# A change to a kernel

A Trainium2 kernel in raw Bass for eight cores. Each change is traced through the code before it is run; then its result is given, and at the end why.

## The inputs

From the reference program:

~~~python
kernel_name = 'mk_seq_preln_d1_jaxref_1024_c8040d'
def setup_inputs(seed: int = 0):
    np.random.seed(seed)
    _w = jnp.asarray
    def _L0_attn_setup():
        import jax, jax.numpy as jnp
        import numpy as np
        HEAD = 8
        BLOCK = 64
        D_MODEL = 1024
        key = jax.random.key(seed)
        ks = jax.random.split(key, 9)
        d = D_MODEL
        s = 0.02
        return {'src': jax.random.normal(ks[0], (4, 4096, d), dtype=jnp.float32), 'Wq': jax.random.normal(ks[1], (d, d), dtype=jnp.float32) * s, 'bq': jax.random.normal(ks[2], (d,), dtype=jnp.float32) * s, 'Wk': jax.random.normal(ks[3], (d, d), dtype=jnp.float32) * s, 'bk': jax.random.normal(ks[4], (d,), dtype=jnp.float32) * s, 'Wv': jax.random.normal(ks[5], (d, d), dtype=jnp.float32) * s, 'bv': jax.random.normal(ks[6], (d,), dtype=jnp.float32) * s, 'Wo': jax.random.normal(ks[7], (d, d), dtype=jnp.float32) * s, 'bo': jax.random.normal(ks[8], (d,), dtype=jnp.float32) * s}
    _L0_attn_in = _L0_attn_setup()
    def _L0_ffn_setup():
        import jax, jax.numpy as jnp
        import numpy as np
        import math
        BETA = 0.9
        THRESHOLD = 1.0
        NUM_STEPS = 5
        ALPHA = 2.0
        @jax.custom_vjp
        def spike_fn(u):
            return (u > 0).astype(u.dtype)
        def _spike_fwd(u):
            return (spike_fn(u), u)
        def _spike_bwd(u, g):
            s = jnp.pi / 2.0 * ALPHA * u
            return (g * (ALPHA / 2.0) / (1.0 + s * s),)
        spike_fn.defvjp(_spike_fwd, _spike_bwd)
        key = jax.random.key(seed)
        k1, k2, k3 = jax.random.split(key, 3)
        n_embd = 1024
        x = jax.random.normal(k1, (4, 2048, n_embd), dtype=jnp.float32)
        W_fc = jax.random.normal(k2, (4 * n_embd, n_embd), dtype=jnp.float32) / math.sqrt(n_embd)
        W_proj = jax.random.normal(k3, (n_embd, 4 * n_embd), dtype=jnp.float32) / math.sqrt(4 * n_embd)
        return {'x': x, 'W_fc': W_fc, 'W_proj': W_proj}
    _L0_ffn_in = _L0_ffn_setup()
    _d = {
        "L0_attn_src": _L0_attn_in["src"],
        "L0_attn_Wq": _L0_attn_in["Wq"],
        "L0_attn_bq": _L0_attn_in["bq"],
        "L0_attn_Wk": _L0_attn_in["Wk"],
        "L0_attn_bk": _L0_attn_in["bk"],
        "L0_attn_Wv": _L0_attn_in["Wv"],
        "L0_attn_bv": _L0_attn_in["bv"],
        "L0_attn_Wo": _L0_attn_in["Wo"],
        "L0_attn_bo": _L0_attn_in["bo"],
        "L0_ffn_W_fc": _L0_ffn_in["W_fc"],
        "L0_ffn_W_proj": _L0_ffn_in["W_proj"],
    }
    _x0 = _d["L0_attn_src"]
    _d["L0_attn_src"] = jax.random.normal(jax.random.fold_in(jax.random.key(seed), 1), (8, 2048, 1024), dtype=_x0.dtype)
    del _x0
    return _d
~~~

## The kernel

This version passes the check below.

~~~python
from contextlib import ExitStack
import numpy as np
import concourse.bass as bass
import concourse.mybir as mybir
from concourse.bass_utils import run_bass_kernel_spmd
F32 = mybir.dt.float32
BF16 = mybir.dt.bfloat16
ALU = mybir.AluOpType
AX = mybir.AxisListType
ACT = mybir.ActivationFunctionType
T = 2048
D = 1024
F = 4096
DKS = float(128 ** (-0.5))
EPS = 1e-5
BETA = 0.9
THRESHOLD = 1.0
NUM_STEPS = 5
def spikes(y):
    f = np.float32
    mem, total = f(0.0), 0
    for _ in range(NUM_STEPS):
        reset = f(THRESHOLD) if mem - f(THRESHOLD) > 0 else f(0.0)
        mem = f(f(f(BETA) * mem) + y) - reset
        total += bool(mem - f(THRESHOLD) > 0)
    return total
def spike_levels():
    levels = []
    for k in range(1, NUM_STEPS + 1):
        lo, hi = np.float32(0.0), np.float32(4.0)
        while np.nextafter(lo, hi) < hi:
            mid = np.float32((np.float64(lo) + np.float64(hi)) / 2)
            if spikes(mid) >= k:
                hi = mid
            else:
                lo = mid
        levels.append(float(lo))
    return levels
def qk_keys(p, heads=range(8)):
    return [(kind, p, h) for h in heads for kind in "qk"]
def v_keys(p):
    return [("v", p, tt, half) for half in range(2) for tt in range(4)]
EARLY_UP = 21
def block_keys(b):
    if b == -1:
        return qk_keys(0)
    if b == 0:
        return qk_keys(1, range(4)) + v_keys(0) + qk_keys(1, range(4, 8)) + v_keys(1)
    if b < 3:
        return qk_keys(b + 1) + v_keys(b + 1)
    return [("up", 0, fc) for fc in range(EARLY_UP)]
BY_BLOCKS = (0, 3)
FIRST_SCORES = (-1, 10)
def scores_four(b, s):
    if (b, s) == FIRST_SCORES:
        return 0, 0
    return (b, s // 8) if b >= 0 and s in (0, 8) and (b, s) != (0, 0) else None
def softmax_pair(b, s):
    slots = [0, 4, 8, 12 if b == 0 else 11]
    return slots.index(s) if b >= 0 and s in slots else None
def turn_p_pair(b, s):
    slots = [2, 6, 10, 14 if b == 0 else 13] if b in BY_BLOCKS else [5, 9, 14, 17]
    return slots.index(s) if b >= 0 and s in slots else None
def values_four(b, s):
    slots = [16, 24] if b == 0 else [14 if b in BY_BLOCKS else 13, 18]
    return slots.index(s) if b >= 0 and s in slots else None
HALVED = 3
WARM, WARM_ASK, WARM_AGAIN = 30, 7, 6
def main_order():
    keys = []
    for b in range(-1, 4):
        keys += block_keys(b)
        if b >= 0:
            keys += [("o", b, tt, half) for tt in range(4) for half in range(2)]
    keys += [("up", 0, fc) for fc in range(EARLY_UP, 32)]
    for t in range(1, 4):
        keys += [("up", t, fc) for fc in range(32)]
    return {k: n for n, k in enumerate(keys)}
LN_STATS, LN_RSTD, LN_SCALE, LN_BLOCKS = 0, 1, 2, 3
EARLY_TURNS = (8, 11, 13, 15)
def ln_unit(b, s, step):
    if b == -1:
        return 4 + EARLY_TURNS.index(s - step + 3) if s - step + 3 in EARLY_TURNS else None
    first, apart = (13, 4) if b == 0 else (3, 4)
    n, rest = divmod(s - first - step, apart)
    return 4 * (b + 2) + n if b <= 2 and rest == 0 and 0 <= n < 4 else None
def ln_turn(b, s):
    return ln_unit(b, s, 3) if b == -1 else None
BY_DMA = 8
LAST = [(2, 0, 512), (2, 512, 512), (3, 0, 512), (3, 512, 256), (3, 768, 256)]
def turn_order():
    keys = [("x", 0)]
    for b in range(-1, 4):
        for s in range(len(block_keys(b))):
            if (i := ln_turn(b, s)) is not None:
                keys.append(("x", i))
            if b not in BY_BLOCKS and (j := turn_p_pair(b, s)) is not None:
                keys.append(("pt", b, j))
    return {k: n for n, k in enumerate(keys)}
def build_nc():
    nc = bass.Bass("TRN2", target_bir_lowering=False)
    x_h = nc.dram_tensor("x", [T, D], F32, kind="ExternalInput").ap()
    wq_h = nc.dram_tensor("Wq", [8, 128, 1024], F32, kind="ExternalInput").ap()
    wk_h = nc.dram_tensor("Wk", [8, 128, 1024], F32, kind="ExternalInput").ap()
    wv_h = nc.dram_tensor("Wv", [2, 128, 4096], F32, kind="ExternalInput").ap()
    wo_h = nc.dram_tensor("Wo", [128, 8192], F32, kind="ExternalInput").ap()
    bias_h = nc.dram_tensor("bqkv", [128, 24], F32, kind="ExternalInput").ap()
    bo_h = nc.dram_tensor("bo", [D], F32, kind="ExternalInput").ap()
    w1_h = nc.dram_tensor("Wfc", [8, 128, 4096], F32, kind="ExternalInput").ap()
    w2_h = nc.dram_tensor("Wpr", [8, 128, 4096], F32, kind="ExternalInput").ap()
    out_h = nc.dram_tensor("out", [T, D], F32, kind="ExternalOutput").ap()
    x2_h = nc.dram_tensor("x2", [T, D], F32, kind="Internal").ap()
    ctx = ExitStack()
    e = ctx.enter_context
    base = (nc.sbuf_base + 63) // 64 * 64
    def at(name, offset, cols, dtype):
        return nc.alloc_sbuf_tensor_at(name, [128, cols], dtype, offset=base + offset)
    W1A, WQ, WK, WV, WO = 0, 49152, 65536, 81920, 98304
    WORK = 114688
    wq_sb = at("wq_sb", WQ, 8192, BF16)
    wk_sb = at("wk_sb", WK, 8192, BF16)
    wv_sb = at("wv_sb", WV, 8192, BF16)
    wo_sb = at("wo_sb", WO, 8192, BF16)
    xnt = [at(f"xnt_{i}", WORK + 8192 * i, 4096, BF16) for i in range(2)]
    q_sb = at("q_sb", WORK + 16384, 4096, BF16)
    k_sb = at("k_sb", WORK + 24576, 4096, BF16)
    V_AT, ATTN_AT = WORK + 32768, WORK + 40960
    v_sb = at("v_sb", V_AT, 4096, BF16)
    attn_sb = at("attn_sb", ATTN_AT, 4096, BF16)
    p_sb = [at(f"p_sb_{i}", WORK + 57344 + 1024 * i, 512, BF16) for i in range(2)]
    pt_sb = [at(f"pt_sb_{i}", WORK + a, 512, BF16) for i, a in enumerate([59392, 60416, 58368, 96256])]
    bo_sb = at("bo_sb", WORK + 61440, 1024, F32)
    h_sb = [at(f"h_sb_{i}", WORK + 1024 * i, 512, BF16) for i in range(32)]
    xn2t = at("xn2t", WORK + 49152, 4096, BF16)
    blk = [at("blk_0", W1A + 32768, 4096, BF16), at("blk_1", WORK, 4096, BF16),
           at("blk_2", WORK + 57344, 4096, BF16)]
    w1_at = [W1A + 8192 * i for i in range(6)] + [WQ, WQ + 8192]
    w2_at = [WK, WK + 8192, WV, WV + 8192, V_AT, ATTN_AT, WO, WO + 8192]
    w1_sb = [at(f"w1_sb_{i}", a, 4096, BF16) for i, a in enumerate(w1_at)]
    w2_sb = [at(f"w2_sb_{i}", a, 4096, BF16) for i, a in enumerate(w2_at)]
    xs = [at(f"xs_{i}", W1A + 32768 + 4096 * i, 1024, F32) for i in range(4)]
    xl = [at(f"xl_{i}", WORK + 65536 + 4096 * i, 1024, F32) for i in range(2)]
    xr = [at(f"xr_{i}", WORK + 73728 + 4096 * i, 1024, F32) for i in range(4)]
    xn = [at(f"xn_{i}", WORK + 90112 + 2048 * i, 1024, BF16) for i in range(2)]
    e_sb = at("e_sb", WORK + 94208, 512, F32)
    acc_sb = at("acc_sb", WORK + 94208, 1024, BF16)
    SMALL = WORK + 97280
    ident = at("ident", SMALL, 128, BF16)
    bias_sb = at("bias_sb", SMALL + 256, 24, F32)
    bqs_sb = at("bqs_sb", SMALL + 352, 8, F32)
    eps_sb = at("eps_sb", SMALL + 384, 1, F32)
    stat = [at(f"stat_{i}", SMALL + 416 + 64 * i, 12, F32) for i in range(2)]
    mv = [at(f"mv_{i}", SMALL + 544 + 32 * i, 2, F32) for i in range(2)]
    lnv = [at(f"lnv_{i}", SMALL + 608 + 32 * i, 1, F32) for i in range(2)]
    rstd = [at(f"rstd_{i}", SMALL + 672 + 32 * i, 1, F32) for i in range(2)]
    nmax = at("nmax", SMALL + 736, 8, F32)
    ssum = at("ssum", SMALL + 768, 8, F32)
    rsum = at("rsum", SMALL + 800, 8, F32)
    table_sb = at("table_sb", SMALL + 832, 1, F32)
    ps_m = [e(nc.psum_tensor(f"ps_m{i}", [128, 512], F32)) for i in range(3)]
    ps_t = e(nc.psum_tensor("ps_t", [128, 1024], BF16))
    ps_y = [e(nc.psum_tensor(f"ps_y{i}", [128, 1024], F32)) for i in range(2)]
    ps_s = ps_y[0]
    ps_v = ps_y[1]
    ps_x = [None] + [y.bitcast(BF16) for y in (ps_y[0][:, 512:1024], ps_v[:, 0:512], ps_v[:, 512:1024])]
    def sem(name):
        return e(nc.semaphore(name))
    ld_xr = [sem(f"ld_xr{i}") for i in range(4)]
    ld_xs = [sem(f"ld_xs{i}") for i in range(4)]
    ld_xl = [sem(f"ld_xl{i}") for i in range(2)]
    ld_bias, ld_bo, ld_wo = sem("ld_bias"), sem("ld_bo"), sem("ld_wo")
    ld_wq = [sem(f"ld_wq{i}") for i in range(8)]
    ld_wk = [sem(f"ld_wk{i}") for i in range(8)]
    ld_wv = [sem(f"ld_wv{i}") for i in range(2)]
    ld_w1 = [sem(f"ld_w1{i}") for i in range(8)]
    ld_w2 = [sem(f"ld_w2{i}") for i in range(8)]
    st_x2 = [sem(f"st_x2{i}") for i in range(4)]
    st_out = [sem(f"st_out{i}") for i in range(4)]
    st_last = sem("st_last")
    full_m = [sem(f"full_m{i}") for i in range(3)]
    free_m = [sem(f"free_m{i}") for i in range(3)]
    full_t, free_t = sem("full_t"), sem("free_t")
    full_x, free_x = sem("full_x"), sem("free_x")
    ve_blk = sem("ve_blk")
    ld_turn = [sem(f"ld_turn{i}") for i in range(2)]
    full_s, free_s = sem("full_s"), sem("free_s")
    full_v, free_v = sem("full_v"), sem("free_v")
    full_y, free_y = sem("full_y"), sem("free_y")
    ac_ln, ac_rstd, ac_exp = sem("ac_ln"), sem("ac_rstd"), sem("ac_exp")
    ve_var, ve_xn, ve_p, ve_sq = sem("ve_var"), sem("ve_xn"), sem("ve_p"), sem("ve_sq")
    ve_pt = sem("ve_pt")
    ve_bqs, ve_eps, ve_out = sem("ve_bqs"), sem("ve_eps"), sem("ve_out")
    ve_c = sem("ve_c")
    gp_id, ve_zero, pe_warm = sem("gp_id"), sem("ve_zero"), sem("pe_warm")
    main_no = main_order()
    turn_no = turn_order()
    levels = spike_levels()
    def bank(key):
        return ps_m[main_no[key] % 3]
    def filled(key):
        return full_m[main_no[key] % 3], main_no[key] // 3 + 1
    def emptied(key):
        return free_m[main_no[key] % 3], main_no[key] // 3 + 1
    def p_buffer(p, j):
        return p_sb[0 if p in BY_BLOCKS else j % 2]
    def pt_buffer(p, j):
        return pt_sb[j if p in BY_BLOCKS else j % 2]
    def p_turned(p, j):
        if p in BY_BLOCKS:
            return ve_pt, 4 * BY_BLOCKS.index(p) + j + 1
        return free_t, turn_no[("pt", p, j)] + 1
    def scores_at(p, bl):
        return (bl % 2, bl // 2) if p in BY_BLOCKS else (bl // 4, bl % 4)
    def values_bank(h):
        return ps_v if h % 4 < 2 else ps_s
    def last_bank(piece):
        tt, first, n = piece
        return ps_m[0][:, 0:n] if piece == LAST[-1] else ps_y[tt % 2][:, first:first + n]
    def ln_source(i):
        if i < 4:
            return xr[i], (ld_xr[i], 16)
        if i < 8:
            return xs[i - 4], (ld_xs[i - 4], 16)
        return xl[i % 2], (ld_xl[i % 2], 64 * ((i - 8) // 2 + 1))
    def turned(i):
        return (full_x, i) if 1 <= i <= 3 else (full_t, turn_no[("x", i)] + 1)
    def turned_copied(i):
        return (free_x, i) if 1 <= i <= 3 else (free_t, turn_no[("x", i)] + 1)
    def turn_bank(i):
        return ps_x[i] if 1 <= i <= 3 else ps_t[:]
    def ln_tile(n):
        return xnt[n % 2] if n < 4 else xn2t
    def tokens(turned_tile, c, first, n):
        return turned_tile[:].rearrange("p (i c t) -> p i c t", i=4, c=8)[:, first:first + n, c, :]
    def tile_turned(n):
        if n < 2:
            return turned_copied(4 * n + 3)
        return ld_turn[n % 2], 256 * (n // 2)
    def blocks_of(n):
        return blk[0 if n < 4 else 1 if n == 4 else 2]
    def tensor_program(E):
        def turn_free(key):
            if turn_no[key] > 0:
                E.wait_ge(free_t, turn_no[key])
        def turn_x(i):
            E.wait_ge(ve_xn, i + 1)
            if i == 0:
                E.wait_ge(gp_id, 2)
            if i == 0 or i > 3:
                turn_free(("x", i))
            for c in range(8):
                m = E.transpose(turn_bank(i)[:, c * 128:(c + 1) * 128],
                                xn[i % 2][:, c * 128:(c + 1) * 128], ident[:])
            m.then_inc(turned(i)[0], 1)
        def main_free(key):
            if main_no[key] >= 3:
                E.wait_ge(free_m[main_no[key] % 3], main_no[key] // 3)
        def q_or_k(key):
            kind, p, h = key
            w_sb, loaded = (wq_sb, ld_wq) if kind == "q" else (wk_sb, ld_wk)
            if h == 0 and kind == "q":
                E.wait_ge(*tile_turned(p))
            if p == 0:
                E.wait_ge(loaded[h], 16)
            main_free(key)
            for c in range(8):
                k0 = h * 1024 + c * 128
                m = E.matmul(bank(key)[:], w_sb[:, k0:k0 + 128], tokens(xnt[p % 2], c, 0, 4),
                             start=(c == 0), stop=(c == 7))
            m.then_inc(filled(key)[0], 1)
        def q_or_k_half(key, half):
            kind, _, h = key
            w_sb, loaded = (wq_sb, ld_wq) if kind == "q" else (wk_sb, ld_wk)
            if half == 0:
                E.wait_ge(loaded[h], 16)
            if key == ("q", 0, 0):
                E.wait_ge(*turned_copied(2 * half))
                E.wait_ge(*turned_copied(2 * half + 1))
            for c in range(8):
                k0 = h * 1024 + c * 128
                m = E.matmul(bank(key)[:, half * 256:(half + 1) * 256], w_sb[:, k0:k0 + 128],
                             tokens(xnt[0], c, 2 * half, 2), start=(c == 0), stop=(c == 7))
            return m
        def v_group(key):
            _, p, tt, half = key
            if p == 0:
                E.wait_ge(ld_wv[half], 16)
            main_free(key)
            for c in range(8):
                k0 = half * 4096 + c * 512
                m = E.matmul(bank(key)[:],
                             xnt[p % 2][:, tt * 1024 + c * 128:tt * 1024 + (c + 1) * 128],
                             wv_sb[:, k0:k0 + 512], start=(c == 0), stop=(c == 7))
            m.then_inc(filled(key)[0], 1)
        def o_group(key):
            _, p, tt, half = key
            if tt == 0 and half == 0:
                E.wait_ge(free_v, 8 * p + 8)
                if p == 0:
                    E.wait_ge(ld_wo, 16 * 8)
            main_free(key)
            for h in range(8):
                k0 = h * 1024 + half * 512
                m = E.matmul(bank(key)[:], attn_sb[:, h * 512 + tt * 128:h * 512 + (tt + 1) * 128],
                             wo_sb[:, k0:k0 + 512], start=(h == 0), stop=(h == 7))
            m.then_inc(filled(key)[0], 1)
        def up_group(key):
            _, t, fc = key
            if fc == 0:
                E.wait_ge(*tile_turned(4 + t))
            if t == 0 and fc % 4 == 0:
                E.wait_ge(ld_w1[fc // 4], 16 * 4)
            main_free(key)
            for c in range(8):
                k0 = (fc % 4) * 1024 + c * 128
                m = E.matmul(bank(key)[:], w1_sb[fc // 4][:, k0:k0 + 128],
                             tokens(xn2t, c, 0, 4),
                             start=(c == 0), stop=(c == 7))
            m.then_inc(filled(key)[0], 1)
        def main(key):
            if key[0] in "qk":
                q_or_k(key)
            elif key[0] == "v":
                v_group(key)
            elif key[0] == "o":
                o_group(key)
            else:
                up_group(key)
        def scores(p, f):
            if f == 0 and p > 0:
                E.wait_ge(free_v, 8 * p)
            if p + f > 0:
                E.wait_ge(free_s, 4 * p + 2 * f)
            for h in range(4 * f, 4 * f + 4):
                E.wait_ge(*emptied(("q", p, h)))
                E.wait_ge(*emptied(("k", p, h)))
                for bl in sorted(range(8), key=lambda bl: scores_at(p, bl)):
                    half, col = scores_at(p, bl)
                    s0 = (h % 4) * 256 + col * 64
                    m = E.matmul(
                        ps_s[half * 64:half * 64 + 64, s0:s0 + 64],
                        q_sb[:, h * 512 + bl * 64:h * 512 + (bl + 1) * 64],
                        k_sb[:, h * 512 + bl * 64:h * 512 + (bl + 1) * 64],
                        start=True, stop=True)
                if h % 2 == 1:
                    m.then_inc(full_s, 1)
        def turn_p(p, j):
            E.wait_ge(ve_p, 4 * p + j + 1)
            turn_free(("pt", p, j))
            for i in range(4):
                m = E.transpose(ps_t[:, i * 128:(i + 1) * 128],
                                p_buffer(p, j)[:, i * 128:(i + 1) * 128], ident[:])
            m.then_inc(full_t, 1)
        def values(p, f):
            E.wait_ge(*p_turned(p, 2 * f + 1))
            E.wait_ge(*emptied(("v", p, 3, f)))
            if p + f > 0:
                E.wait_ge(free_v, 8 * p + 4 * f)
            E.wait_ge(free_s, 4 * p + 4)
            for h in range(4 * f, 4 * f + 4):
                for bl in range(8):
                    kb = (bl % 2) * 64
                    pt = pt_buffer(p, h // 2)[kb:kb + 64, :]
                    if p in BY_BLOCKS:
                        probs = pt.rearrange("p (b g t) -> p g b t", b=2, g=8)[:, (h % 2) * 4 + bl // 2, :, :]
                    else:
                        p0 = (h % 2) * 256 + (bl % 4) // 2 * 128 + (bl // 4) * 64
                        probs = pt[:, p0:p0 + 64]
                    o0 = (bl % 2) * 512 + (h % 2) * 256 + (bl // 2) * 64
                    v0 = (bl // 2) * 1024 + h * 128
                    m = E.matmul(values_bank(h)[:, o0:o0 + 64], v_sb[kb:kb + 64, v0:v0 + 128],
                                 probs, start=True, stop=True)
                if h % 2 == 1:
                    m.then_inc(full_v, 1)
        def y_free(t, tt):
            n = 4 * t + tt
            if n < 2:
                E.wait_ge(free_v, 32)
            else:
                E.wait_ge(free_y, n - 1)
        def down_step(out, t, tt, fc, first, n):
            if tt == 0 and first == 0:
                E.wait_ge(ve_sq, 32 * t + fc + 1)
                if t == 0 and fc % 4 == 0:
                    E.wait_ge(ld_w2[fc // 4], 16 * 4 if fc < 16 else 16)
            k0 = (fc % 4) * 1024 + first
            return E.matmul(out,
                            h_sb[fc][:, tt * 128:(tt + 1) * 128],
                            w2_sb[fc // 4][:, k0:k0 + n], start=(fc == 0), stop=(fc == 31))
        E.wait_ge(ve_zero, 1)
        for i in range(WARM):
            m = E.matmul(ps_m[2][:], attn_sb[:, 0:128], attn_sb[:, 0:512], start=True, stop=True)
            if i == WARM_ASK:
                m.then_inc(pe_warm, 1)
        turn_x(0)
        turn_x(1)
        for _ in range(WARM_AGAIN):
            E.matmul(ps_m[2][:], attn_sb[:, 0:128], attn_sb[:, 0:512], start=True, stop=True)
        for s, key in enumerate(block_keys(-1)[:HALVED]):
            q_or_k_half(key, 0)
            if s < 2:
                turn_x(2 + s)
        for b in range(-1, 4):
            for s, key in enumerate(block_keys(b)):
                if (i := ln_turn(b, s)) is not None:
                    turn_x(i)
                if b not in BY_BLOCKS and (j := turn_p_pair(b, s)) is not None:
                    turn_p(b, j)
                if (which := scores_four(b, s)) is not None:
                    scores(*which)
                if (f := values_four(b, s)) is not None:
                    values(b, f)
                if b == -1 and s < HALVED:
                    q_or_k_half(key, 1).then_inc(filled(key)[0], 1)
                else:
                    main(key)
            if b >= 0:
                for tt in range(4):
                    for half in range(2):
                        main(("o", b, tt, half))
        for fc in range(EARLY_UP, 32):
            main(("up", 0, fc))
        for t in range(4):
            if t > 0:
                for fc in range(32):
                    main(("up", t, fc))
            for tt in range(4):
                y_free(t, tt)
                if t == 3 and tt >= 2:
                    for piece in (piece for piece in LAST if piece[0] == tt):
                        if piece == LAST[-1]:
                            E.wait_ge(free_m[0], sum(n % 3 == 0 for n in main_no.values()))
                        for fc in range(32):
                            m = down_step(last_bank(piece), t, tt, fc, *piece[1:])
                        m.then_inc(full_y, 1)
                    continue
                for fc in range(32):
                    for half in range(2):
                        m = down_step(ps_y[tt % 2][:, half * 512:(half + 1) * 512],
                                      t, tt, fc, half * 512, 512)
                m.then_inc(full_y, 1)
    def scalar_program(E):
        def ln_rstd(i):
            E.wait_ge(ve_var, i + 1)
            E.activation(lnv[i % 2][:], mv[i % 2][:, 1:2], ACT.Ln,
                         bias=eps_sb[:, 0:1]).then_inc(ac_ln, 1)
            E.wait_ge(ac_ln, i + 1)
            E.activation(rstd[i % 2][:], lnv[i % 2][:], ACT.Exp, scale=-0.5).then_inc(ac_rstd, 1)
        def turn_copy(i):
            E.wait_ge(*turned(i))
            E.copy(ln_tile(i // 4)[:, i % 4 * 1024:(i % 4 + 1) * 1024],
                   turn_bank(i)).then_inc(turned_copied(i)[0], 1)
        def main(key):
            E.wait_ge(*filled(key))
            if key[0] == "q":
                h = key[2]
                if key == ("q", 0, 0):
                    E.wait_ge(ve_bqs, 1)
                    E.wait_ge(ld_bias, 16)
                m = E.activation(q_sb[:, h * 512:(h + 1) * 512], bank(key)[:], ACT.Identity,
                                 bias=bqs_sb[:, h:h + 1], scale=DKS)
            elif key[0] == "k":
                h = key[2]
                m = E.activation(k_sb[:, h * 512:(h + 1) * 512], bank(key)[:], ACT.Identity,
                                 bias=bias_sb[:, 8 + h:9 + h])
            elif key[0] == "v":
                v0 = key[2] * 1024 + key[3] * 512
                m = E.copy(v_sb[:, v0:v0 + 512], bank(key)[:])
            else:
                m = E.activation(h_sb[key[2]][:], bank(key)[:], ACT.Relu)
            m.then_inc(emptied(key)[0], 1)
        def exps(p, j):
            E.wait_ge(free_s, 4 * p + j + 1)
            E.activation(e_sb[:], e_sb[:], ACT.Exp).then_inc(ac_exp, 1)
        def store_x2(p, tt):
            for half in range(2):
                E.wait_ge(*emptied(("o", p, tt, half)))
            j = 4 * p + tt
            E.dma_start(out=x2_h[j * 128:(j + 1) * 128, :], in_=xr[tt][:]).then_inc(st_x2[tt], 16)
        def value_copy(p, h):
            E.wait_ge(full_v, 4 * p + h // 2 + 1)
            src = bass.AP(values_bank(h)[:].tensor, (h % 2) * 256,
                          [[1024, 128], [512, 2], [64, 4], [1, 64]])
            dst = bass.AP(attn_sb[:].tensor, h * 512, [[4096, 128], [64, 2], [128, 4], [1, 64]])
            E.activation(dst, src, ACT.Identity,
                         bias=bias_sb[:, 16 + h:17 + h]).then_inc(free_v, 1)
        E.dma_start(out=bias_sb[:], in_=bias_h).then_inc(ld_bias, 16)
        E.wait_ge(ve_eps, 1)
        E.activation(table_sb[:], eps_sb[:], ACT.Ln)
        ln_rstd(0)
        ln_rstd(1)
        turn_copy(0)
        turn_copy(1)
        ln_rstd(2)
        ln_rstd(3)
        turn_copy(2)
        turn_copy(3)
        for b in range(-1, 4):
            for s, key in enumerate(block_keys(b)):
                if (i := ln_turn(b, s)) is not None:
                    turn_copy(i)
                if (f := values_four(b, s)) is not None:
                    value_copy(b, 4 * f)
                    value_copy(b, 4 * f + 1)
                if (i := ln_unit(b, s, LN_RSTD)) is not None:
                    ln_rstd(i)
                if b < 1 or key[0] != "v":
                    main(key)
                if f is not None:
                    value_copy(b, 4 * f + 2)
                    value_copy(b, 4 * f + 3)
                if (j := softmax_pair(b, s)) is not None:
                    exps(b, j)
            if b >= 0:
                for tt in range(4):
                    store_x2(b, tt)
        for fc in range(EARLY_UP, 32):
            main(("up", 0, fc))
        for t in range(4):
            if t > 0:
                for fc in range(32):
                    main(("up", t, fc))
            if t < 3:
                i = 20 + 4 * t
                for j in range(4):
                    ln_rstd(i + j)
    def vector_program(E):
        steps = 0
        def chained(instruction):
            nonlocal steps
            steps += 1
            instruction.then_inc(ve_c, 1)
            return steps
        def ln_stats(i):
            src, loaded = ln_source(i)
            E.wait_ge(*loaded)
            chained(E.bn_stats(stat[i % 2][:, 0:6], src[:, 0:512]))
            n = chained(E.bn_stats(stat[i % 2][:, 6:12], src[:, 512:1024]))
            E.wait_ge(ve_c, n)
            E.bn_aggr(mv[i % 2][:], stat[i % 2][:]).then_inc(ve_var, 1)
        def ln_scale(i):
            src, _ = ln_source(i)
            E.wait_ge(ac_rstd, i + 1)
            if 2 <= i < BY_DMA + 2:
                E.wait_ge(*turned(i - 2))
            elif i >= BY_DMA + 2:
                E.wait_ge(ve_blk, i - 2 - BY_DMA + 1)
            E.tensor_scalar(xn[i % 2][:], src[:], mv[i % 2][:, 0:1], rstd[i % 2][:, 0:1],
                            ALU.subtract, ALU.mult).then_inc(ve_xn, 1)
        def ln_blocks(i):
            n, u = divmod(i, 4)
            if u == 0 and n in (3, 6, 7):
                E.wait_ge(*tile_turned(n - 1))
            E.wait_ge(ve_xn, i + 1)
            dst = blocks_of(n)[:].rearrange("p (a c u t) -> p c a u t", a=4, c=8, u=4)
            E.transpose(dst[:, :, :, u, :],
                        xn[i % 2][:].rearrange("p (c a t) -> p c a t", c=8, a=4)).then_inc(ve_blk, 1)
        def softmax_shift(p, j):
            s8 = ps_s[:, j % 2 * 512:(j % 2 + 1) * 512].rearrange("p (g k) -> p g k", g=8)
            E.wait_ge(full_s, 4 * p + j + 1)
            c = chained(E.tensor_reduce(nmax[:], s8, AX.X, ALU.max, negate=True))
            E.wait_ge(ve_c, c)
            E.tensor_tensor(e_sb[:].rearrange("p (g k) -> p g k", g=8), s8,
                            nmax[:].unsqueeze(2).broadcast_to([128, 8, 64]),
                            ALU.add).then_inc(free_s, 1)
        def softmax_scale(p, j):
            e8 = e_sb[:].rearrange("p (g k) -> p g k", g=8)
            E.wait_ge(ac_exp, 4 * p + j + 1)
            c = chained(E.tensor_reduce(ssum[:], e8, AX.X, ALU.add))
            E.wait_ge(ve_c, c)
            c = chained(E.reciprocal(rsum[:], ssum[:]))
            E.wait_ge(ve_c, c)
            if p in BY_BLOCKS and j > 0:
                E.wait_ge(*p_turned(p, j - 1))
            if p == 1 and j == 1:
                E.wait_ge(full_v, 4)
            E.tensor_tensor(p_buffer(p, j)[:].rearrange("p (g k) -> p g k", g=8), e8,
                            rsum[:].unsqueeze(2).broadcast_to([128, 8, 64]),
                            ALU.mult).then_inc(ve_p, 1)
        def p_turn(p, j):
            blocks = p_buffer(p, j)[:].rearrange("p (g b t) -> p g b t", g=8, b=2)
            turned = pt_buffer(p, j)[:].rearrange("p (b g t) -> p g b t", b=2, g=8)
            if p > 0:
                E.wait_ge(full_v, 4 * p)
            E.wait_ge(ve_p, 4 * p + j + 1)
            c = chained(E.transpose(turned, blocks))
            E.wait_ge(ve_c, c)
            for r in range(4):
                half, to = r % 2, r // 2 * 2 + 1 - r % 2
                m = E.transpose(turned[32 * to:32 * to + 32, :, half, :],
                                blocks[32 * r:32 * r + 32, :, 1 - half, :])
            m.then_inc(ve_pt, 1)
        def p_copy(p, j):
            E.wait_ge(full_t, turn_no[("pt", p, j)] + 1)
            E.tensor_copy(pt_buffer(p, j)[:], ps_t[:, 0:512]).then_inc(free_t, 1)
        def v_copy(key):
            _, p, tt, half = key
            E.wait_ge(*filled(key))
            v0 = tt * 1024 + half * 512
            E.tensor_copy(v_sb[:, v0:v0 + 512], bank(key)[:]).then_inc(emptied(key)[0], 1)
        def add_bo(p, tt):
            E.wait_ge(ld_xr[tt], 16 * (p + 1))
            if p == 0 and tt == 0:
                E.wait_ge(ld_bo, 16)
            return chained(E.tensor_tensor(xr[tt][:], xr[tt][:], bo_sb[:], ALU.add))
        def o_add(p, tt, added):
            E.wait_ge(ve_c, added)
            for half in range(2):
                key = ("o", p, tt, half)
                hs = slice(half * 512, (half + 1) * 512)
                E.wait_ge(*filled(key))
                E.tensor_tensor(xr[tt][:, hs], bank(key)[:], xr[tt][:, hs],
                                ALU.add).then_inc(emptied(key)[0], 1)
        def square(t, fc):
            E.wait_ge(*emptied(("up", t, fc)))
            E.tensor_tensor(h_sb[fc][:], h_sb[fc][:], h_sb[fc][:], ALU.mult).then_inc(ve_sq, 1)
        def spike_count(y, acc, x, before, last):
            if before > 0:
                E.wait_ge(ve_out, before)
            c = chained(E.tensor_single_scalar(acc, y, levels[0], ALU.is_gt))
            for level in levels[1:]:
                E.wait_ge(ve_c, c)
                m = E.scalar_tensor_tensor(acc, y, level, acc, ALU.is_gt, ALU.add)
                if level != levels[-1]:
                    c = chained(m)
            m.then_inc(free_y, 1)
            E.wait_ge(free_y, last)
            E.scalar_tensor_tensor(x, acc, 1.0 / NUM_STEPS, x, ALU.mult,
                                   ALU.add).then_inc(ve_out, 1)
        def outputs(t, tt):
            n = 4 * t + tt
            E.wait_ge(full_y, n + 1)
            E.wait_ge(ld_xr[tt], 16 * (5 + t))
            spike_count(ps_y[tt % 2][:], acc_sb[:], xr[tt][:], n, n + 1)
        E.memset(eps_sb[:], EPS).then_inc(ve_eps, 1)
        E.memset(attn_sb[:, 0:512], 0.0).then_inc(ve_zero, 1)
        ln_stats(0)
        ln_stats(1)
        ln_scale(0)
        ln_scale(1)
        ln_stats(2)
        ln_stats(3)
        ln_scale(2)
        ln_scale(3)
        E.wait_ge(ld_bias, 16)
        E.tensor_single_scalar(bqs_sb[:], bias_sb[:, 0:8], DKS, ALU.mult).then_inc(ve_bqs, 1)
        for b in range(-1, 4):
            keys = block_keys(b)
            added = {}
            for s, key in enumerate(keys):
                if (j := softmax_pair(b, s)) is not None:
                    softmax_shift(b, j)
                if (j := turn_p_pair(b, s)) is not None:
                    if b in BY_BLOCKS:
                        p_turn(b, j)
                    else:
                        p_copy(b, j)
                if (i := ln_unit(b, s, LN_SCALE)) is not None:
                    ln_scale(i)
                if b >= 0 and (i := ln_unit(b, s, LN_BLOCKS)) is not None:
                    ln_blocks(i)
                if (i := ln_unit(b, s, LN_STATS)) is not None:
                    ln_stats(i)
                if s > 0 and (j := softmax_pair(b, s - 1)) is not None:
                    softmax_scale(b, j)
                if b > 0 and key[0] == "v":
                    v_copy(key)
                if b == 3 and s > 0:
                    square(0, s - 1)
                if b >= 0 and s >= len(keys) - 4:
                    tt = s - (len(keys) - 4)
                    added[tt] = add_bo(b, tt)
            if b == 3:
                square(0, EARLY_UP - 1)
            if b >= 0:
                for tt in range(4):
                    o_add(b, tt, added[tt])
        for fc in range(EARLY_UP, 32):
            square(0, fc)
        for t in range(4):
            if t > 0:
                outputs(t - 1, 3)
                for fc in range(32):
                    square(t, fc)
            if t < 3:
                i = 20 + 4 * t
                ln_stats(i)
                ln_stats(i + 1)
                for j in (i, i + 1):
                    ln_scale(j)
                    ln_blocks(j)
                ln_stats(i + 2)
                outputs(t, 0)
                ln_scale(i + 2)
                ln_blocks(i + 2)
                ln_stats(i + 3)
                ln_scale(i + 3)
                ln_blocks(i + 3)
            else:
                outputs(t, 0)
            outputs(t, 1)
            if t < 3:
                outputs(t, 2)
        for n, (tt, first, cols) in enumerate(LAST):
            cs = slice(first, first + cols)
            E.wait_ge(full_y, 15 + n)
            E.wait_ge(ld_xr[tt], 16 * 8)
            spike_count(last_bank((tt, first, cols)), acc_sb[:, cs], xr[tt][:, cs],
                        max(14, 13 + n if n < 4 else 16), 15 + n)
    def gpsimd_program(E):
        def w_load(dst, src, done):
            E.dma_start(out=dst, in_=src).then_inc(done, 16)
        def store_out(t, tt):
            j = 4 * t + tt
            E.wait_ge(ve_out, j + 1)
            E.dma_start(out=out_h[j * 128:(j + 1) * 128, :], in_=xr[tt][:]).then_inc(st_out[tt], 16)
        def w_pieces(dst, src, done):
            for j in range(src.shape[1] // 1024):
                w_load(dst[:, j * 1024:(j + 1) * 1024], src[:, j * 1024:(j + 1) * 1024], done)
        def w1_load(i):
            w_pieces(w1_sb[i], w1_h[i], ld_w1[i])
        def w2_load(i):
            if i < 4:
                w_pieces(w2_sb[i], w2_h[i], ld_w2[i])
            else:
                w_load(w2_sb[i][:], w2_h[i], ld_w2[i])
        E.iota(ident[:], [[1, 128]], base=0, channel_multiplier=-1,
               allow_small_or_imprecise_dtypes=True).then_inc(gp_id, 1)
        E.wait_ge(gp_id, 1)
        E.tensor_single_scalar(ident[:], ident[:], 0.0, ALU.is_equal).then_inc(gp_id, 1)
        E.wait_ge(pe_warm, 1)
        for h in range(8):
            hs = slice(h * 1024, (h + 1) * 1024)
            if h >= 2:
                E.wait_ge(ld_wq[h - 2], 16)
            w_load(wq_sb[:, hs], wq_h[h], ld_wq[h])
            if h >= 2:
                E.wait_ge(ld_wk[h - 2], 16)
            w_load(wk_sb[:, hs], wk_h[h], ld_wk[h])
        for half in range(2):
            E.wait_ge(ld_wk[6 + half], 16)
            w_load(wv_sb[:, half * 4096:(half + 1) * 4096], wv_h[half], ld_wv[half])
        E.wait_ge(*filled(("v", 0, 0, 0)))
        w_pieces(wo_sb, wo_h, ld_wo)
        E.wait_ge(*filled(("q", 1, 4)))
        w1_load(0)
        E.wait_ge(*filled(("v", 1, 0, 0)))
        w1_load(1)
        E.wait_ge(*filled(("q", 2, 0)))
        w1_load(5)
        E.wait_ge(*filled(("q", 2, 4)))
        w1_load(2)
        E.wait_ge(*filled(("v", 2, 0, 0)))
        w1_load(3)
        E.wait_ge(*tile_turned(3))
        w1_load(4)
        E.wait_ge(*filled(("q", 3, 7)))
        w1_load(6)
        w1_load(7)
        E.wait_ge(*filled(("k", 3, 7)))
        w2_load(0)
        w2_load(1)
        E.wait_ge(*filled(("v", 3, 3, 1)))
        w2_load(2)
        w2_load(3)
        E.wait_ge(full_v, 16)
        w2_load(4)
        E.wait_ge(*filled(("o", 3, 3, 1)))
        w2_load(5)
        w2_load(6)
        w2_load(7)
        for t in range(3):
            for tt in range(4):
                store_out(t, tt)
    def sync_program(E):
        def rows(src, j):
            return src[j * 128:(j + 1) * 128, :]
        def xl_load(i):
            n, u = divmod(i, 4)
            if i >= 10:
                E.wait_ge(ve_xn, i - 1)
            src = (x_h if n < 4 else x2_h)[n % 4 * 512:(n % 4 + 1) * 512, :]
            if n >= 4:
                for tt in range(4):
                    E.wait_ge(st_x2[tt], 16 * (n - 3))
            for g in range(4):
                r = 128 * g + 32 * u
                E.dma_start(out=xl[i % 2][32 * g:32 * g + 32, :],
                            in_=src[r:r + 32, :]).then_inc(ld_xl[i % 2], 16)
        def xr_load(k, tt):
            src = rows(x_h, 4 * k + tt) if k < 4 else rows(x2_h, 4 * (k - 4) + tt)
            if 0 < k < 5:
                E.wait_ge(st_x2[tt], 16 * k)
            elif k > 4:
                E.wait_ge(st_out[tt], 16 * (k - 4))
            E.dma_start(out=xr[tt][:], in_=src).then_inc(ld_xr[tt], 16)
        def turn_tile(n):
            E.wait_ge(ve_blk, 4 * n + 4 - BY_DMA)
            if n < 4:
                E.wait_ge(*filled(("v", n - 2, 3, 1)))
            elif n > 4:
                E.wait_ge(*filled(("up", n - 5, 31)))
            dst = ln_tile(n)
            for i in range(4):
                for a in range(4):
                    E.dma_start(out=dst[32 * a:32 * a + 32, i * 1024:(i + 1) * 1024],
                                in_=blocks_of(n)[32 * i:32 * i + 32, a * 1024:(a + 1) * 1024]
                                ).then_inc(ld_turn[n % 2], 16)
        for tt in range(4):
            xr_load(0, tt)
        for i in range(4):
            E.wait_ge(ld_wk[i + 1], 16)
            E.dma_start(out=xs[i][:], in_=rows(x_h, 4 + i)).then_inc(ld_xs[i], 16)
        E.wait_ge(ld_wv[1], 16)
        E.dma_start(out=bo_sb[:], in_=bass.AP(bo_h.tensor, 0, [[0, 128], [1, 1024]])).then_inc(ld_bo, 16)
        xl_load(8)
        xl_load(9)
        for b in range(3):
            for i in (4 * b + 10, 4 * b + 11):
                xl_load(i)
            if b > 0:
                for tt in range(4):
                    xr_load(b, tt)
            for i in (4 * b + 12, 4 * b + 13):
                xl_load(i)
            turn_tile(b + 2)
        for tt in range(4):
            xr_load(3, tt)
        xl_load(22)
        xr_load(4, 0)
        E.wait_ge(ld_w2[7], 16)
        for tt in range(1, 4):
            xr_load(4, tt)
        xl_load(23)
        turn_tile(5)
        for t in range(1, 4):
            if t < 3:
                for i in (4 * t + 20, 4 * t + 21):
                    xl_load(i)
            for tt in range(4):
                xr_load(4 + t, tt)
            if t < 3:
                for i in (4 * t + 22, 4 * t + 23):
                    xl_load(i)
                turn_tile(5 + t)
        for tt in range(2):
            E.wait_ge(ve_out, 13 + tt)
            E.dma_start(out=rows(out_h, 12 + tt), in_=xr[tt][:]).then_inc(st_last, 16)
        for n, (tt, first, cols) in enumerate(LAST):
            cs = slice(first, first + cols)
            E.wait_ge(ve_out, 15 + n)
            E.dma_start(out=rows(out_h, 12 + tt)[:, cs], in_=xr[tt][:, cs]).then_inc(st_last, 16)
        for tt in range(4):
            E.wait_ge(st_out[tt], 16 * 3)
        E.wait_ge(st_last, 16 * 7)
    with nc.Block() as block:
        @block.tensor
        def _(E):
            tensor_program(E)
        @block.vector
        def _(E):
            vector_program(E)
        @block.scalar
        def _(E):
            scalar_program(E)
        @block.gpsimd
        def _(E):
            gpsimd_program(E)
        @block.sync
        def _(E):
            sync_program(E)
    ctx.close()
    return nc
_NC_CACHE = None
def get_nc():
    global _NC_CACHE
    if _NC_CACHE is None:
        _NC_CACHE = build_nc()
    return _NC_CACHE
def kernel(L0_attn_src, L0_attn_Wq, L0_attn_bq, L0_attn_Wk, L0_attn_bk,
           L0_attn_Wv, L0_attn_bv, L0_attn_Wo, L0_attn_bo,
           L0_ffn_W_fc, L0_ffn_W_proj):
    nc = get_nc()
    def f32(a):
        return np.asarray(a, dtype=np.float32)
    def whole(a):
        return np.ascontiguousarray(a)
    x = f32(L0_attn_src)
    def by_head(w):
        return whole(f32(w).reshape(8, 128, 8, 128).transpose(2, 1, 0, 3).reshape(8, 128, 1024))
    wv = f32(L0_attn_Wv).reshape(8, 128, 2, 512).transpose(2, 1, 0, 3).reshape(2, 128, 4096)
    wo = f32(L0_attn_Wo).reshape(8, 128, 1024).transpose(1, 0, 2).reshape(128, 8192)
    bias = np.stack([f32(b).reshape(8, 128) for b in (L0_attn_bq, L0_attn_bk, L0_attn_bv)])
    w1 = f32(L0_ffn_W_fc).reshape(8, 4, 128, 8, 128).transpose(0, 4, 1, 3, 2).reshape(8, 128, 4096)
    w2 = f32(L0_ffn_W_proj).reshape(1024, 8, 4, 128).transpose(1, 3, 2, 0).reshape(8, 128, 4096)
    common = {
        "Wq": by_head(L0_attn_Wq),
        "Wk": by_head(L0_attn_Wk),
        "Wv": whole(wv),
        "Wo": whole(wo),
        "bqkv": whole(bias.transpose(2, 0, 1).reshape(128, 24)),
        "bo": whole(f32(L0_attn_bo)),
        "Wfc": whole(w1),
        "Wpr": whole(w2),
    }
    in_maps = [dict(common, x=whole(x[c])) for c in range(8)]
    res = run_bass_kernel_spmd(nc, in_maps, core_ids=list(range(8)))
    return np.stack([res.results[c]["out"] for c in range(8)], axis=0)
~~~

## The check

Each version is built for the chip and then run in the instruction-level simulator with its race detector on. The run must end, and the outputs must be finite and agree with the reference within bounds. A version can fail by a data race, a semaphore race, a deadlock, NaN or inf, wrong values, a read of memory that it has not written, or a refusal by the build. The simulator fills memory that was never written with NaN and refuses most reads of bytes that still belong to an earlier tile. The race detector takes semaphore waits and drains, with what follows from them, as order. Queue order serves between TensorE's matmuls and transposes, except in the row-tile case below; on another engine it does not order a compute instruction's write after an earlier compute instruction's read, whatever the distance. It also counts as data races, when nothing orders them, two engines on one PSUM bank and 32-partition quadrant, reads included; two matmuls from different row tiles of one tiling mode into one bank and quadrant; and two Pool instructions in which different Q7 cores both read or both write the same 16 partitions, the cores being counted from each operand's start partition. A wait on an engine's compute instruction covers its earlier compute instructions. Most reads of SBUF or PSUM bytes last written under another tensor's name are refused, padding included.

## Change 1, to the kernel above

~~~diff
--- before.py
+++ after.py
@@ -49,20 +49,22 @@
     if b < 3:
         return qk_keys(b + 1) + v_keys(b + 1)
     return [("up", 0, fc) for fc in range(EARLY_UP)]
-BY_BLOCKS = (0, 3)
+BLOCK_PAIRS = (4, 2, 2, 4)
+def by_blocks(b, j):
+    return j < BLOCK_PAIRS[b]
 FIRST_SCORES = (-1, 10)
 def scores_four(b, s):
     if (b, s) == FIRST_SCORES:
         return 0, 0
     return (b, s // 8) if b >= 0 and s in (0, 8) and (b, s) != (0, 0) else None
 def softmax_pair(b, s):
-    slots = [0, 4, 8, 12 if b == 0 else 11]
+    slots = [0, 4, 8, 11 if b == 3 else 12]
     return slots.index(s) if b >= 0 and s in slots else None
 def turn_p_pair(b, s):
-    slots = [2, 6, 10, 14 if b == 0 else 13] if b in BY_BLOCKS else [5, 9, 14, 17]
+    slots = [2, 6, 10, 14 if b == 0 else 13] if b in (0, 3) else [2, 6, 13, 17]
     return slots.index(s) if b >= 0 and s in slots else None
 def values_four(b, s):
-    slots = [16, 24] if b == 0 else [14 if b in BY_BLOCKS else 13, 18]
+    slots = [16, 24] if b == 0 else [14, 18] if b == 3 else [15, 19]
     return slots.index(s) if b >= 0 and s in slots else None
 HALVED = 3
 WARM, WARM_ASK, WARM_AGAIN = 30, 7, 6
@@ -94,7 +96,7 @@
         for s in range(len(block_keys(b))):
             if (i := ln_turn(b, s)) is not None:
                 keys.append(("x", i))
-            if b not in BY_BLOCKS and (j := turn_p_pair(b, s)) is not None:
+            if (j := turn_p_pair(b, s)) is not None and not by_blocks(b, j):
                 keys.append(("pt", b, j))
     return {k: n for n, k in enumerate(keys)}
 def build_nc():
@@ -127,7 +129,7 @@
     V_AT, ATTN_AT = WORK + 32768, WORK + 40960
     v_sb = at("v_sb", V_AT, 4096, BF16)
     attn_sb = at("attn_sb", ATTN_AT, 4096, BF16)
-    p_sb = [at(f"p_sb_{i}", WORK + 57344 + 1024 * i, 512, BF16) for i in range(2)]
+    p_sb = at("p_sb", WORK + 57344, 512, BF16)
     pt_sb = [at(f"pt_sb_{i}", WORK + a, 512, BF16) for i, a in enumerate([59392, 60416, 58368, 96256])]
     bo_sb = at("bo_sb", WORK + 61440, 1024, F32)
     h_sb = [at(f"h_sb_{i}", WORK + 1024 * i, 512, BF16) for i in range(32)]
@@ -201,16 +203,12 @@
         return full_m[main_no[key] % 3], main_no[key] // 3 + 1
     def emptied(key):
         return free_m[main_no[key] % 3], main_no[key] // 3 + 1
-    def p_buffer(p, j):
-        return p_sb[0 if p in BY_BLOCKS else j % 2]
-    def pt_buffer(p, j):
-        return pt_sb[j if p in BY_BLOCKS else j % 2]
     def p_turned(p, j):
-        if p in BY_BLOCKS:
-            return ve_pt, 4 * BY_BLOCKS.index(p) + j + 1
+        if by_blocks(p, j):
+            return ve_pt, sum(BLOCK_PAIRS[:p]) + j + 1
         return free_t, turn_no[("pt", p, j)] + 1
-    def scores_at(p, bl):
-        return (bl % 2, bl // 2) if p in BY_BLOCKS else (bl // 4, bl % 4)
+    def scores_at(p, h, bl):
+        return (bl % 2, bl // 2) if by_blocks(p, h // 2) else (bl // 4, bl % 4)
     def values_bank(h):
         return ps_v if h % 4 < 2 else ps_s
     def last_bank(piece):
@@ -334,8 +332,8 @@
             for h in range(4 * f, 4 * f + 4):
                 E.wait_ge(*emptied(("q", p, h)))
                 E.wait_ge(*emptied(("k", p, h)))
-                for bl in sorted(range(8), key=lambda bl: scores_at(p, bl)):
-                    half, col = scores_at(p, bl)
+                for bl in sorted(range(8), key=lambda bl: scores_at(p, h, bl)):
+                    half, col = scores_at(p, h, bl)
                     s0 = (h % 4) * 256 + col * 64
                     m = E.matmul(
                         ps_s[half * 64:half * 64 + 64, s0:s0 + 64],
@@ -349,7 +347,7 @@
             turn_free(("pt", p, j))
             for i in range(4):
                 m = E.transpose(ps_t[:, i * 128:(i + 1) * 128],
-                                p_buffer(p, j)[:, i * 128:(i + 1) * 128], ident[:])
+                                p_sb[:, i * 128:(i + 1) * 128], ident[:])
             m.then_inc(full_t, 1)
         def values(p, f):
             E.wait_ge(*p_turned(p, 2 * f + 1))
@@ -360,8 +358,8 @@
             for h in range(4 * f, 4 * f + 4):
                 for bl in range(8):
                     kb = (bl % 2) * 64
-                    pt = pt_buffer(p, h // 2)[kb:kb + 64, :]
-                    if p in BY_BLOCKS:
+                    pt = pt_sb[h // 2][kb:kb + 64, :]
+                    if by_blocks(p, h // 2):
                         probs = pt.rearrange("p (b g t) -> p g b t", b=2, g=8)[:, (h % 2) * 4 + bl // 2, :, :]
                     else:
                         p0 = (h % 2) * 256 + (bl % 4) // 2 * 128 + (bl // 4) * 64
@@ -404,7 +402,7 @@
             for s, key in enumerate(block_keys(b)):
                 if (i := ln_turn(b, s)) is not None:
                     turn_x(i)
-                if b not in BY_BLOCKS and (j := turn_p_pair(b, s)) is not None:
+                if (j := turn_p_pair(b, s)) is not None and not by_blocks(b, j):
                     turn_p(b, j)
                 if (which := scores_four(b, s)) is not None:
                     scores(*which)
@@ -504,8 +502,7 @@
                     value_copy(b, 4 * f + 1)
                 if (i := ln_unit(b, s, LN_RSTD)) is not None:
                     ln_rstd(i)
-                if b < 1 or key[0] != "v":
-                    main(key)
+                main(key)
                 if f is not None:
                     value_copy(b, 4 * f + 2)
                     value_copy(b, 4 * f + 3)
@@ -570,16 +567,14 @@
             E.wait_ge(ve_c, c)
             c = chained(E.reciprocal(rsum[:], ssum[:]))
             E.wait_ge(ve_c, c)
-            if p in BY_BLOCKS and j > 0:
+            if j > 0:
                 E.wait_ge(*p_turned(p, j - 1))
-            if p == 1 and j == 1:
-                E.wait_ge(full_v, 4)
-            E.tensor_tensor(p_buffer(p, j)[:].rearrange("p (g k) -> p g k", g=8), e8,
+            E.tensor_tensor(p_sb[:].rearrange("p (g k) -> p g k", g=8), e8,
                             rsum[:].unsqueeze(2).broadcast_to([128, 8, 64]),
                             ALU.mult).then_inc(ve_p, 1)
         def p_turn(p, j):
-            blocks = p_buffer(p, j)[:].rearrange("p (g b t) -> p g b t", g=8, b=2)
-            turned = pt_buffer(p, j)[:].rearrange("p (b g t) -> p g b t", b=2, g=8)
+            blocks = p_sb[:].rearrange("p (g b t) -> p g b t", g=8, b=2)
+            turned = pt_sb[j][:].rearrange("p (b g t) -> p g b t", b=2, g=8)
             if p > 0:
                 E.wait_ge(full_v, 4 * p)
             E.wait_ge(ve_p, 4 * p + j + 1)
@@ -591,13 +586,10 @@
                                 blocks[32 * r:32 * r + 32, :, 1 - half, :])
             m.then_inc(ve_pt, 1)
         def p_copy(p, j):
+            if p > 0 and j == 2:
+                E.wait_ge(full_v, 4 * p)
             E.wait_ge(full_t, turn_no[("pt", p, j)] + 1)
-            E.tensor_copy(pt_buffer(p, j)[:], ps_t[:, 0:512]).then_inc(free_t, 1)
-        def v_copy(key):
-            _, p, tt, half = key
-            E.wait_ge(*filled(key))
-            v0 = tt * 1024 + half * 512
-            E.tensor_copy(v_sb[:, v0:v0 + 512], bank(key)[:]).then_inc(emptied(key)[0], 1)
+            E.tensor_copy(pt_sb[j][:], ps_t[:, 0:512]).then_inc(free_t, 1)
         def add_bo(p, tt):
             E.wait_ge(ld_xr[tt], 16 * (p + 1))
             if p == 0 and tt == 0:
@@ -651,7 +643,7 @@
                 if (j := softmax_pair(b, s)) is not None:
                     softmax_shift(b, j)
                 if (j := turn_p_pair(b, s)) is not None:
-                    if b in BY_BLOCKS:
+                    if by_blocks(b, j):
                         p_turn(b, j)
                     else:
                         p_copy(b, j)
@@ -663,8 +655,6 @@
                     ln_stats(i)
                 if s > 0 and (j := softmax_pair(b, s - 1)) is not None:
                     softmax_scale(b, j)
-                if b > 0 and key[0] == "v":
-                    v_copy(key)
                 if b == 3 and s > 0:
                     square(0, s - 1)
                 if b >= 0 and s >= len(keys) - 4:
~~~

### Trace

1. Hunks in order.
- `BLOCK_PAIRS = (4, 2, 2, 4)` with `by_blocks(b, j)` replaces `BY_BLOCKS`. Blocks 1 and 2 get softmax slots 0,4,8,12, turn slots 2,6,13,17 and value slots 15,19.
- `turn_order` now lists only pairs 2 and 3 of blocks 1 and 2.
- `p_sb` becomes one 1 KiB tensor. `pt_sb[j]` is used directly with j 0..3.
- `p_turned` counts on `ve_pt` or `free_t` per pair.
- `scores_at` takes h; `values` picks its layout per head.
- Scalar now runs `main(key)` for every v key; `v_copy` leaves Vector.
- `softmax_scale` waits for the previous pair when `j > 0`; the `full_v` wait for (1,1) is gone.
- `p_copy` gains a `full_v` wait at j = 2.

2. Names. `p_buffer`, `pt_buffer`, `BY_BLOCKS` and `v_copy` lose their last uses in `turn_p`, `values`, `p_turn`, `p_copy`, `softmax_scale` and the two program loops. At b = -1 `turn_p_pair` gives None, so `by_blocks` is not called there.

3. Bytes. `p_sb` covers WORK+57344..58368 and `pt_sb[2]` 58368..59392; then come `pt_sb[0]`, `pt_sb[1]`, and `bo_sb` at 61440. `pt_sb[3]` covers 96256..97280, after `e_sb` and before SMALL. No name now overlaps `pt_sb[2]` within the attention blocks.

4. Do the `ve_pt` counts agree? `p_turn` increments once per call: 4, 2, 2, 4. Waits are p=0: 1..4, p=1: 5,6, p=2: 7,8, p=3: 9..12. They match `sum(BLOCK_PAIRS[:p]) + j + 1`.

5. `free_t` and `full_t`. The order is x0, x4..x7 (0..4), pt(1,2)=5, pt(1,3)=6, pt(2,2)=7, pt(2,3)=8. Tensor's `turn_p(1,2)` waits `free_t` 5, Vector waits `full_t` 6 and then raises `free_t` to 6. The chain continues to 9.

6. Layout of a mixed block. In block 1, heads 0..3 use `(bl % 2, bl // 2)`. The block transpose puts keys of bl at partitions (bl%2)*64, and `values` reads group (h%2)*4 + bl//2, which is the form of block 0. Heads 4..7 use (bl//4, bl%4). For h=5, bl=6: p partition 64+q, column 256+128+k. Transpose i=3 gives row k, column 384+64+q. `values` computes kb=0, p0=256+128+64=448, which agrees. For bl=7, column 256+192+k becomes row 64+k with kb=64, also right. Four 64-column scores per half still fill each head's 256 columns.

7. Can `p_sb`, now single, be overwritten while it is read? Block 1: scale j=0 at s=1, turn at s=2; scale j=1 at s=5 waits `ve_pt` 5; turn at s=6; scale j=2 at s=9 waits `ve_pt` 6. Tensor transposes j=2 at s=13, and Vector's loop reaches `p_copy(1,2)` before scale j=3 at the same s, which waits `free_t` 6. Across blocks, scale(2,0) follows `p_copy(1,3)`, which waited `full_t` 7, so Tensor's reads are over. For scale(1,0) the last reader is `p_turn(0,3)` on Vector; the wait `E.wait_ge(ve_c, c)` just before the write covers earlier Vector instructions. The deleted `full_v` wait guarded the old second p buffer, whose bytes were also `pt_sb[2]`; the new write does not touch them.

8. `pt_sb` overwritten against the previous block's values? `p_turn(1,0)` waits `full_v` 4, the full count after values(0,1), since each pair of heads increments once. `p_copy(1,2)` repeats that wait, and `p_copy(1,3)` stands behind it on Vector. Block 2 uses 8 and block 3 uses 12.

9. Is `values` covered? values(1,0) waits `ve_pt` 6, which covers pair 0 on the same engine. values(1,1) waits `free_t` 7, incremented by the copy of pair 3 after that of pair 2. Both wait `free_s` 8, after the shift at s=12, before entering `ps_s`; f=1 also waits `free_v` 12.

10. v copies on Scalar. In block 1, v(2,tt,0) are s=16..19 and v(2,tt,1) s=20..23. Scalar writes `v_sb` after `filled(key)`. The first writes the half of heads 0..3, last read by values(1,0) at s=15; v(2,0,1) follows values(1,1) at s=19. TensorE completes matmuls in program order, as the Trainium skill's TensorE page states, so the semaphore covers those reads. Readers in block 2 wait `emptied(("v", p, 3, f))`, now a Scalar increment that covers tt 0..2. `free_m` has Scalar then Vector (o) increments, but each refill of a bank waits for the former emptying, so counts stay ordered.

11. Vector lost its `filled(v)` waits. Did anything rest on them? `ln_blocks(16)` in block 2 writes `blk_1`, which lies over `xnt_0`, read by the v(2) groups. `o_add(1, ...)` waits `filled(("o", 1, tt, half))`, later on Tensor than v(2), before block 2 starts. Closed there. `blk_2` over p and pt bytes is first written after `o_add(3)`, which follows values(3,1). `add_bo` writes only `xr` and has its own load waits.

12. Deadlock walk, block 1. Scalar s=12: rstd needs the stats of Vector s=11; main; `exps(1,3)` needs the shift of Vector s=12, which needs scores at Tensor s=8, which need `free_s` 6 from shifts at s=0 and 4. Vector s=13 `p_copy` needs Tensor s=13, which needs main keys up to 12, so emptied key 9 from Scalar s=9. Then scale j=3 needs `ac_exp` of Scalar s=12. Tensor s=15 values have their inputs; Scalar s=15 copies follow. Vector s=15 stats feed Scalar s=16; Vector s=17 `p_copy(1,3)` needs Tensor s=17, needing emptied key 13 and `ve_p` 8. Tensor s=19 needs `free_v` 12 from Scalar s=15 and `free_t` 7. Nothing points backwards. Block 2 repeats this with +4 counts.

13. `e_sb` reuse: a shift writes `e_sb` after its own `ve_c` wait, which covers the earlier scale read on Vector; `exps` was awaited through `ac_exp`. PSUM: Scalar reads a `ps_m` bank only between filled and emptied, and Vector no longer reads v banks. `ps_t` in blocks 1 and 2 passes only between Tensor and Vector. A bf16 write of `v_sb` from fp32 PSUM by Scalar is legal and already occurs in block 0.

14. Weighing. No place stayed open. The riskiest new access is the write into the single `p_sb` after Tensor's transposes, closed by `E.wait_ge(*p_turned(p, j - 1))`; next is `blk_1` after the lost v waits, closed by `o_add`'s `filled` wait. The forecast is that the version passes.

Verdict before the run: it passes the check (chance of passing: 91 in 100).

### Result

The version passed the check.

## Why change 1 passed

A near version failed with a data race:

~~~text
RaceCondition: Single-core race (core 0)
WRITE(pt_sb_0_55) without proper synchronization with prior op READ(pt_sb_0_55) which is PE instruction #889, but this WRITE is only synchronized with PE instructions through #880.
Prior Instruction I-1196 :  PE Matmult out=[dt.float32@ps_y1_set:[[1024, 128], [1, 64]]] in=[dt.bfloat16@pt_sb_0_55_set:[[512, 64], [256, 2], [1, 32]], dt.bfloat16@v_sb_51_set:[[4096, 64], [1, 128]]] start_tensor_calc=True stop_tensor_calc=True tile_size=(64, 128) tile_position=(0, 0) 
Current Instruction I-4777 : DVE TensorCopy out=[dt.bfloat16@pt_sb_0_55_set:[[512, 128], [1, 512]]] in=[dt.bfloat16@ps_t_set:[[1024, 128], [1, 512]]]  update:S[free_t]++1
~~~

From that version to this one (the hunks that bear on the fault; one other is left out):

~~~diff
--- before.py
+++ after.py
@@ -59,11 +59,11 @@
     return (b, s // 8) if b >= 0 and s in (0, 8) and (b, s) != (0, 0) else None
 def softmax_pair(b, s):
-    slots = [0, 4, 8, 12 if b == 0 else 11]
+    slots = [0, 4, 8, 11 if b == 3 else 12]
     return slots.index(s) if b >= 0 and s in slots else None
 def turn_p_pair(b, s):
-    slots = [2, 6, 10, 14 if b == 0 else 13] if b in (0, 3) else [2, 6, 14, 17]
+    slots = [2, 6, 10, 14 if b == 0 else 13] if b in (0, 3) else [2, 6, 13, 17]
     return slots.index(s) if b >= 0 and s in slots else None
 def values_four(b, s):
-    slots = [16, 24] if b == 0 else [14 if b == 3 else 15, 18]
+    slots = [16, 24] if b == 0 else [14, 18] if b == 3 else [15, 19]
     return slots.index(s) if b >= 0 and s in slots else None
 HALVED = 3
@@ -130,5 +130,5 @@
     v_sb = at("v_sb", V_AT, 4096, BF16)
     attn_sb = at("attn_sb", ATTN_AT, 4096, BF16)
-    p_sb = [at(f"p_sb_{i}", WORK + 57344 + 1024 * i, 512, BF16) for i in range(2)]
+    p_sb = at("p_sb", WORK + 57344, 512, BF16)
     pt_sb = [at(f"pt_sb_{i}", WORK + a, 512, BF16) for i, a in enumerate([59392, 60416, 58368, 96256])]
     bo_sb = at("bo_sb", WORK + 61440, 1024, F32)
@@ -204,8 +204,4 @@
     def emptied(key):
         return free_m[main_no[key] % 3], main_no[key] // 3 + 1
-    def p_buffer(p, j):
-        return p_sb[0 if by_blocks(p, j) else j % 2]
-    def pt_buffer(p, j):
-        return pt_sb[j if by_blocks(p, j) else j % 2]
     def p_turned(p, j):
         if by_blocks(p, j):
@@ -363,5 +359,5 @@
                 for bl in range(8):
                     kb = (bl % 2) * 64
-                    pt = pt_buffer(p, h // 2)[kb:kb + 64, :]
+                    pt = pt_sb[h // 2][kb:kb + 64, :]
                     if by_blocks(p, h // 2):
                         probs = pt.rearrange("p (b g t) -> p g b t", b=2, g=8)[:, (h % 2) * 4 + bl // 2, :, :]
@@ -572,12 +568,12 @@
             c = chained(E.reciprocal(rsum[:], ssum[:]))
             E.wait_ge(ve_c, c)
-            if by_blocks(p, j) and j > 0:
+            if j > 0:
                 E.wait_ge(*p_turned(p, j - 1))
-            E.tensor_tensor(p_buffer(p, j)[:].rearrange("p (g k) -> p g k", g=8), e8,
+            E.tensor_tensor(p_sb[:].rearrange("p (g k) -> p g k", g=8), e8,
                             rsum[:].unsqueeze(2).broadcast_to([128, 8, 64]),
                             ALU.mult).then_inc(ve_p, 1)
         def p_turn(p, j):
-            blocks = p_buffer(p, j)[:].rearrange("p (g b t) -> p g b t", g=8, b=2)
-            turned = pt_buffer(p, j)[:].rearrange("p (b g t) -> p g b t", b=2, g=8)
+            blocks = p_sb[:].rearrange("p (g b t) -> p g b t", g=8, b=2)
+            turned = pt_sb[j][:].rearrange("p (b g t) -> p g b t", b=2, g=8)
             if p > 0:
                 E.wait_ge(full_v, 4 * p)
@@ -591,6 +587,8 @@
             m.then_inc(ve_pt, 1)
         def p_copy(p, j):
+            if p > 0 and j == 2:
+                E.wait_ge(full_v, 4 * p)
             E.wait_ge(full_t, turn_no[("pt", p, j)] + 1)
-            E.tensor_copy(pt_buffer(p, j)[:], ps_t[:, 0:512]).then_inc(free_t, 1)
+            E.tensor_copy(pt_sb[j][:], ps_t[:, 0:512]).then_inc(free_t, 1)
         def add_bo(p, tt):
             E.wait_ge(ld_xr[tt], 16 * (p + 1))
~~~

The easiest place to break is `pt_sb` within one block. In blocks 1 and 2, `values(b, 0)` now stands at s=15. The turn and copy of pair 2 come earlier, at s=13. `values(b, 0)` still needs pairs 0 and 1 intact. `E.tensor_copy(pt_sb[j][:], ps_t[:, 0:512])` puts pairs 2 and 3 in `pt_sb[2]` and `pt_sb[3]`, and `values` reads `pt_sb[h // 2]`.

The near version's `pt_sb[j if by_blocks(p, j) else j % 2]` sent pair 2 into `pt_sb[0]`. Its copy waits only for the turn's `full_t`, and the turn precedes `values` on Tensor. The message shows this: a DVE TensorCopy from `ps_t` is ordered only through PE #880, while a matmul reads `pt_sb_0` as #889. The gap likely is the eight matmuls of the s=14 key, which makes the pair `p_copy(b, 2)` against `values(b, 0)`. The block is not named.

The passing kernel also used `j % 2`, but ran `values(b, 0)` at s=13, before the turn at s=14, so the `full_t` wait covered the reads.

`pt_sb[2]` occupies the bytes of the old second p buffer, so `p_sb` had to become single. `if j > 0` with `E.wait_ge(*p_turned(p, j - 1))` keeps that safe. The deciding rule is the check's: a write after another engine's read needs a wait covering that read.

On a chip. No chip run of this version is shown, and a pass in the simulator leaves that open.

The trace in hindsight. The forecast was right. Step 3, with distinct byte ranges for the `pt_sb` buffers, and step 6, with the per-pair layout, carry the result. Step 8 tested `pt_sb` only against the previous block. No step asked whether pair 2 could overwrite pair 0 before `values(b, 0)`, which is the near version's fault, and step 14 ranked `p_sb` as riskiest instead.

Step 12 is false in "Block 2 repeats this with +4 counts". `free_v` rises by 8, from 12 to 20. `free_t` rises by 2, from 7 to 9, and the `ve_pt` wait rises by 2, from 6 to 8. Only counts such as `free_s`, `ve_p` and `full_v` rise by 4. The absence of deadlock is unaffected.

The pass settles, for the simulator, the lost `v_copy` waits of step 11.

To carry over. When a consumer moves later than the next producer's turn, check that the buffer index keeps every still-unread pair apart, and that any buffer given new use shares no bytes with a live one.
